# A change to a kernel

A Trainium2 kernel in raw Bass. Each change is traced through the code before it is run; then its result is given, and at the end why.

## The inputs

From the reference program:

~~~python
kernel_name = 'mk_seq_preln_d1_jaxref_r8_34bab7'
~~~

The reference program's inputs, by name, type and shape:

~~~text
L0_attn_x: float32 [2, 2048, 128]
L0_attn_in_W: float32 [128, 128]
L0_attn_in_b: float32 [128]
L0_attn_log_dt: float32 [128]
L0_attn_C: float32 [128, 32, 2]
L0_attn_log_A_real: float32 [128, 32]
L0_attn_A_imag: float32 [128, 32]
L0_attn_D_skip: float32 [128]
L0_attn_glu_W: float32 [256, 128]
L0_attn_glu_b: float32 [256]
L0_attn_out_W: float32 [128, 128]
L0_attn_out_b: float32 [128]
L0_ffn_router_w: float32 [128, 14]
L0_ffn_rms_w: float32 [14, 128]
L0_ffn_w1: float32 [14, 128, 256]
L0_ffn_w2: float32 [14, 256, 128]
L0_ffn_rms_w_s: float32 [2, 128]
L0_ffn_w1_s: float32 [2, 128, 256]
L0_ffn_w2_s: float32 [2, 256, 128]
~~~

## The kernel

This version passes the check below. Parts that the changes do not touch are left out, as marked.

~~~python
from contextlib import ExitStack
import numpy as np
import concourse.bass as bass
from concourse import mybir
F32 = mybir.dt.float32
U32 = mybir.dt.uint32
ALU = mybir.AluOpType
ACT = mybir.ActivationFunctionType
AX = mybir.AxisListType
P = 128
LN_EPS = 1e-5
RMS_EPS = 1.1920929e-07
# ... lines 13 to 19 left out
def build_kernel(nc, x, in_w, in_b, log_dt, c_par, log_a, a_imag, d_skip, glu_w, glu_b,
                 out_w, out_b, router_w, rms_w, w1, w2, rms_ws, w1s, w2s, out):
    B, L, D = x.shape
    N = a_imag.shape[1]
    NT = B * L // P
    NC = L // P
    NPAIR = D // 2
    NG, HG = 4, D // 4
    PG = HG // 2
    NX = D // 4
    E, ES, HID = w1.shape[0], w1s.shape[0], w1.shape[2]
    EA, HC = E + ES, HID // P
    TOKENS = B * L
    ROUTES = 2 * TOKENS
    STEP = 6
    NBLK = -(-(ROUTES // P + E - 1) // STEP) * STEP
    UNROLL = 2 * STEP
    LOOPS = (NBLK - STEP) // UNROLL
    LOADS = NBLK - STEP + UNROLL
    RB = TOKENS // P + 1
    NULL = E * RB
    NROW = (NULL + 1) * P
# ... lines 42 to 52 stand in the diff
        def sb(name, shape, dt=F32):
            return ctx.enter_context(nc.sbuf_tensor(name, shape, dt))
        def sem(name):
            return ctx.enter_context(nc.semaphore(name))
        bank = [ctx.enter_context(nc.psum_tensor(f"bank{i}", [P, 512], F32)) for i in range(8)]
        x_sb = sb("x_sb", [P, NT, D])
        xn = sb("xn", [P, NT, D])
# ... lines 60 to 63 left out
        area = sb("area", [P, 13312])
        v2_flat = v2[:].rearrange("p q s -> p (q s)")
# ... lines 66 to 79 left out
        y_sb = xn
        w1_sb = v1_flat[:, 4096:8192].rearrange("p (e m) -> p e m", e=EA)
        w2_sb = v1_flat[:, 0:4096].rearrange("p (e c d) -> p e c d", e=EA, c=HC)
        h0T = v2_flat[:, 0:4096]
# ... lines 84 to 97 stand in the diff
        exch = sb("exch", [P, P])
        srow = sb("srow", [P, 1])
        halfpi = sb("halfpi", [P, 1])
        mhalf = sb("mhalf", [P, NT])
        inb_bc = sb("inb_bc", [P, D])
        outb_bc = sb("outb_bc", [P, D])
        glub = sb("glub", [P, 2])
        dskip = sb("dskip", [HG, NG])
        wnat = v2[:, NPAIR - 4:NPAIR, :]
        wT = sb("wT", [P, 4, P])
# ... lines 108 to 131 left out
        stats = sb("stats", [P, NT, 6])
        mv = sb("mv", [P, NT, 2])
        ve = sb("ve", [P, NT])
        vars2 = sb("vars2", [P, CH, 2, 4])
# ... lines 136 to 149 stand in the diff
        rw = sb("rw", [P, E])
# ... lines 151 to 159 stand in the diff
        ptab = sb("ptab", [P, E], U32)
        xs_dram = nc.dram_tensor("xs_dram", [NROW, ROW], F32, kind="Internal")
        y_dram = nc.dram_tensor("y_dram", [ROUTES, D], F32, kind="Internal")
        ab_dram = nc.dram_tensor("ab_dram", [D, 2 * N], F32, kind="Internal")
        kp_dram = nc.dram_tensor("kp_dram", [D, 256], F32, kind="Internal")
# ... lines 165 to 170 left out
        dve_step = sem("dve_step")
# ... lines 172 to 174 left out
        abb_in = [sem(f"abb_in{g}") for g in range(NG)]
        abb_used = sem("abb_used")
        turns_ready = sem("turns_ready")
        psin_ready = sem("psin_ready")
        inv_ready = sem("inv_ready")
# ... lines 180 to 186 stand in the diff
        xn_act = sem("xn_act")
        wT_ps = sem("wT_ps")
        wT_ready = sem("wT_ready")
# ... lines 190 to 210 left out
        t0_ps = sem("t0_ps")
# ... lines 212 to 227 left out
        ew2_in = sem("ew2_in")
# ... lines 229 to 232 left out
        yT_ready = sem("yT_ready")
        ag_ps = sem("ag_ps")
        sg_ready = sem("sg_ready")
# ... lines 236 to 250 stand in the diff
        rank_ps = sem("rank_ps")
        pos_ready = sem("pos_ready")
        sh_ps = sem("sh_ps")
        sh_ready = sem("sh_ready")
        so_ps = sem("so_ps")
        so_added = sem("so_added")
        rows_out = sem("rows_out")
        xs_in = [sem(f"xs_in{z}") for z in range(UNROLL)]
# ... lines 259 to 359 left out
        def _(pool):
            g_ = nc.gpsimd
            steps = [0]
            def link(ins):
                steps[0] += 1
                ins.then_inc(pool_step, 1)
                pool.wait_ge(pool_step, steps[0])
# ... lines 367 to 439 left out
            g_.engine_nop().then_inc(q_ready, 1)
# ... lines 441 to 443 left out
            power(2)
            power(3)
# ... lines 446 to 461 stand in the diff
                link(g_.tensor_tensor(x_sb[:, rows], x_sb[:, rows], xn[:, rows], ALU.add))
                g_.tensor_tensor(x_sb[:, rows], x_sb[:, rows], outb_bc[:].unsqueeze(1).broadcast_to([P, 8, D]),
                                 ALU.add).then_inc(r0_ready, 1)
            pool.wait_ge(v1_dve, NG)
            pool.wait_ge(v1_pool, NG)
            g_.memset(area[:, 8192:12288], 0.0).then_inc(sbd_zero, 1)
            pool.wait_ge(scan_half, 1)
            for b in range(B):
                weigh_states(g_, link, b, 0, HALF).then_inc(mul_pool, 1)
# ... lines 471 to 503 stand in the diff
                                        in_=yb[:, z, :], in_offset=None, bounds_check=last_row,
                                        oob_is_err=False).then_inc(yb_out[z], 16)
# ... lines 506 to 508 left out
            with pool.Fori(0, LOOPS) as it:
                for z in range(UNROLL):
                    pool.wait_ge(yb_ready, it * UNROLL + (STEP + z + 1 + 2))
                    g_.sem_inc(pool_turn, 1)
                    send_block(z % STEP)
        @block.vector
        def _(dve):
            v = nc.vector
            steps = [0]
            def link(ins):
                steps[0] += 1
                ins.then_inc(dve_step, 1)
                dve.wait_ge(dve_step, steps[0])
# ... lines 522 to 666 left out
            for b in range(B):
                link(weigh_states(v, link, b, HALF, NC - 1))
                v.engine_nop().then_inc(mul_ready, 1)
            dve.wait_ge(sbd_zero, 1)
            for b in range(B):
                for k in (1, 3):
                    for r in range(2):
                        dst, src = state_copy(k, r, b, HALF, NC - 1)
                        last = v.tensor_copy(dst, src)
            last.then_inc(sbd_dve, 1)
            for i in range(1, 8, 2):
# ... lines 678 to 783 stand in the diff
            link(v.tensor_scalar(nb[0:1], nb[0:1], MAGIC, None, ALU.add))
            link(v.tensor_scalar(nb[0:1], nb[0:1], -MAGIC, None, ALU.add))
            link(v.tensor_tensor_scan(cnb[0:1], ones[0:1, 0:E], nb[0:1], 0.0, ALU.mult, ALU.add))
# ... lines 787 to 793 stand in the diff
            link(v.tensor_scalar(etab[0:1, :], esum[:, 0:NBLK + STEP], float(HID), None, ALU.mult))
# ... lines 795 to 801 stand in the diff
                r = dve.value_load(etab[0:1, bass.ds(at, 1)], min_val=0, max_val=(E - 1) * HID)
                v.tensor_copy(wc[:, z % STEP], v1_flat.rearrange("p (w m) -> p w m", w=2)[:, :, bass.ds(r, HID)]).then_inc(wc_ready, 1)
            dve.wait_ge(w1_ready, CH)
# ... lines 805 to 812 stand in the diff
                dve.wait_ge(yb_ps, n + 4)
                v.tensor_copy(ybi[:, z:z + 1].bitcast(U32), xs[:, row, D:D + 1].bitcast(U32))
# ... lines 815 to 819 left out
            with dve.Fori(0, LOOPS) as it:
# ... lines 821 to 826 stand in the diff
                link(v.tensor_tensor(x_sb[:, rows], x_sb[:, rows], yl[:, rows, 0:D], ALU.add))
                v.tensor_tensor(x_sb[:, rows], x_sb[:, rows], yl[:, rows, D:2 * D], ALU.add).then_inc(sum_ready, 1)
        @block.scalar
        def _(act):
            a = nc.scalar
            steps = [0]
            def link(ins):
                steps[0] += 1
                ins.then_inc(act_step, 1)
                act.wait_ge(act_step, steps[0])
# ... lines 837 to 844 left out
            act.dma_start(rw[:], router_w).then_inc(rms_in, 16)
            act.dma_start(dskip[:], d_skip.rearrange("(g p) -> p g", p=HG), allow_slow_non_contiguous=True).then_inc(b_in, 16)
            def evict_xnT(i):
# ... lines 848 to 850 left out
                a.copy(xnT[:, i % 2, :], bank[i % 2][:]).then_inc(xnT_ready, 1)
            act.wait_ge(const_ready, 1)
# ... lines 853 to 859 stand in the diff
                a.activation(mag[:, g].rearrange("p (h n) -> p h n", h=HG), abb[g][:, :, 0:N], ACT.Exp,
                             scale=srow[:, 0:1]).then_inc(mag_ready, 1)
            def sines(g):
                act.wait_ge(arg_ready, g + 1)
                a.activation(trig[:, g % 2, 1], trig[:, g % 2, 1], ACT.Sin, scale=TWO_PI)
                a.activation(trig[:, g % 2, 0], trig[:, g % 2, 0], ACT.Sin, scale=-TWO_PI,
                             bias=halfpi[:]).then_inc(trig_ready, 1)
# ... lines 867 to 879 left out
            def normalise_x(g):
                act.wait_ge(scaled, 1)
                for i in range(8 * g, 8 * g + 8):
                    last = a.activation(xn[:, i, :], x_sb[:, i, :], ACT.Identity, bias=nmr[:, i:i + 1],
                                        scale=rstd[:, i:i + 1])
# ... lines 885 to 924 left out
            for b in range(B):
                act.wait_ge(mul_ready, b + 1)
                for k in (0, 2):
                    for r in range(2):
                        dst, src = state_copy(k, r, b, HALF, NC - 1)
# ... lines 930 to 936 left out
            for c in range(HC):
                act.dma_start(w2_sb[:, 0:E, c], w2.rearrange("e (c p) d -> c p e d", c=HC)[c]).then_inc(ew2_in, 16)
                act.dma_start(w2_sb[:, E:EA, c], w2s.rearrange("e (c p) d -> c p e d", c=HC)[c]).then_inc(ew2_in, 16)
            act.wait_ge(t0_ps, 4)
# ... lines 941 to 943 left out
            for i in range(0, 8, 2):
                act.wait_ge(yq_ps, i + 1)
                a.copy(y_tiles(i), bank[i][:].rearrange("p (x k c) -> p c x k", x=4, k=4)).then_inc(y_ready, 1)
            def copy_yT(c):
# ... lines 948 to 994 stand in the diff
                act.wait_ge(xt_ps, n + 1)
                act.wait_ge(hid_ps, n + 1)
                a.copy(xsT[:, z % 3], bank[z % 2][:, 0:P]).then_inc(xt_ready, 1)
            def silu(n, z):
                act.wait_ge(hid_ps, n + 4)
                act.wait_ge(yb_ps, n + 1)
                a.activation(act_sb[:, z % 3], bank[2 + z % 2][:, 0:HID], ACT.Silu).then_inc(act_ready, 1)
# ... lines 1002 to 1009 left out
            with act.Fori(0, LOOPS) as it:
# ... lines 1011 to 1016 stand in the diff
            pe.wait_ge(const_ready, 1)
# ... lines 1018 to 1021 left out
            tr(bank[5][:, 0:EA], rmsn[:], ident[0:EA, 0:EA]).then_inc(wT_ps, 1)
# ... lines 1023 to 1116 left out
            for i in range(8):
                pe.wait_ge(yq_ready, i + 1)
                for q in range(4):
                    last = tr(bank[i][:, P * q:P * q + P], yq[:, 512 * i + P * q:512 * i + P * q + P], ident[:])
                last.then_inc(yq_ps, 1)
# ... lines 1122 to 1136 stand in the diff
                pe.wait_ge(aT_ready, c + 1)
                if c:
                    pe.wait_ge(x2_ready, c)
                for q in range(4):
                    last = mm(bank[4][:, P * q:P * q + P], aT[:, c % 2, P * q:P * q + P], wT[:, 3, :], start=True, stop=True)
                last.then_inc(o_ps, 1)
            def turn_h0(c):
                pe.wait_ge(h0_ready, c + 1)
                if c:
                    pe.wait_ge(hT_ready, c)
                for q in range(4):
                    last = tr(bank[5][:, P * q:P * q + P], hx[:, 4 * c + q, 0, 0:D], ident[:])
# ... lines 1149 to 1212 stand in the diff
                tr(bank[z % 2][:, 0:P], xs[:, z % UNROLL, 0:D], ident[:]).then_inc(xt_ps, 1)
            def first_matrix(n, z):
# ... lines 1215 to 1237 left out
            with pe.Fori(0, LOOPS) as it:
                for z in range(UNROLL):
# ... lines 1240 to 1245 stand in the diff
def kernel(**inputs):
    import concourse.bacc as bacc
# ... lines 1248 to 1258 left out
~~~

## The check

Each version is built for the chip and then run in the instruction-level simulator with its race detector on. The run must end, and the outputs must be finite and agree with the reference within bounds. A version can fail by a data race, a semaphore race, a deadlock, NaN or inf, wrong values, a read of memory that it has not written, or a refusal by the build. The simulator fills memory that was never written with NaN and refuses most reads of bytes that still belong to an earlier tile.

## Change 1, to the kernel above

~~~diff
--- before.py
+++ after.py
@@ -42,11 +42,13 @@
     ROW = D + 2
     NOWHERE = 1 << 20
     CH = NT // 4
-    EARLY = 1
-    BATCH = [(0, 3 * CH // 8), (3 * CH // 8, CH)]
-    RANKS = 4 * E * BATCH[0][1]
+    TILES = 4
+    RSQRT_SEED = float(0x5F1FFFF9)
+    SH_FIRST, SH_LOOP = 20, 2
+    SH_BANKS = (0, 2, 3, 4, 5)
     T0_ORDER = (0, 1, 3, 2)
     HALF = NC // 2
+    assert SH_FIRST + SH_LOOP * LOOPS == NT
     assert (NBLK - STEP) % UNROLL == 0 and (B, L, D, N) == (2, 2048, 128, 32) and (E, ES, HID) == (14, 2, 256)
     ctx = ExitStack()
     with ctx:
@@ -84,14 +86,22 @@
         yT = v2_flat[:, 4096:5120].rearrange("p (z m) -> p z m", z=2)
         aT = v2_flat[:, 5120:6144].rearrange("p (z m) -> p z m", z=2)
         sg = v2_flat[:, 6144:7168].rearrange("p (z m) -> p z m", z=2)
+        ga = v2_flat[:, 7168:8192].rearrange("p (z m) -> p z m", z=2)
         hx = area[:, 0:NT * 2 * ROW].rearrange("p (i k c) -> p i k c", i=NT, k=2)
-        ysh = xn[:].rearrange("p i d -> p (i d)").rearrange("p (z e m) -> p z e m", z=2, e=ES * HC)
         u_flat = u[:].rearrange("p h c -> p (h c)")
-        rt = [u_flat[:, 448 * i:448 * i + 448] for i in range(9)]
+        lg, lgm, gt = [u_flat[:, 64 * i:64 * i + TILES * E].rearrange("p (i e) -> p i e", e=E) for i in range(3)]
+        oh, sel = [u_flat[:, 192 + 128 * i:192 + 128 * i + 2 * TILES * E].rearrange("p (k i e) -> p k i e", k=2, e=E)
+                   for i in range(2)]
+        seen, upto, first = [u_flat[:, 448 + 128 * i:448 + 128 * i + (TILES + 1) * E].rearrange("p (e i) -> p e i", e=E)
+                             for i in range(3)]
+        best = u_flat[:, 896:896 + 8 * TILES].rearrange("p (i n) -> p i n", i=TILES)
+        which = u_flat[:, 960:960 + 8 * TILES].bitcast(U32).rearrange("p (i n) -> p i n", i=TILES)
+        esum, bsum = [u_flat[0:1, 1024 + 128 * i:1024 + 128 * i + LOADS] for i in range(2)]
         xs = area[:, NT * 2 * ROW:NT * 2 * ROW + UNROLL * ROW].rearrange("p (z c) -> p z c", z=UNROLL)
-        xsT = v2_flat[:, 0:384].rearrange("p (z c) -> p z c", z=3)
-        act_sb = v2_flat[:, 384:1152].rearrange("p (z c) -> p z c", z=3)
-        yb = v2_flat[:, 1152:1152 + STEP * D].rearrange("p (z c) -> p z c", z=STEP)
+        xsT = area[:, 9880:10264].rearrange("p (z c) -> p z c", z=3)
+        act_sb = area[:, 10264:11032].rearrange("p (z c) -> p z c", z=3)
+        yb = area[:, 11032:11032 + STEP * D].rearrange("p (z c) -> p z c", z=STEP)
+        ysh = area[:, 11800:12824].rearrange("p (z e m) -> p z e m", z=2, e=ES * HC)
         wc = v2_flat[:, 5120:8192].rearrange("p (z w c) -> p z w c", z=STEP, w=2)
         yl = area[:, 0:8192].rearrange("p (i m) -> p i m", i=NT)
         ident = sb("ident", [P, P])
@@ -136,14 +146,15 @@
         root0 = sb("root0", [P, CH, 2, 4])
         roott = sb("roott", [P, CH, 2, 4])
         roots = sb("roots", [P, CH, 2, 4])
+        shift = sb("shift", [P, CH, 4])
+        glubh = sb("glubh", [P, 1])
         rs0 = sb("rs0", [P, NT])
         rs1 = sb("rs1", [P, NT])
         rstd = sb("rstd", [P, NT])
         nmr = sb("nmr", [P, NT])
         upper = sb("upper", [P, P])
         ones = sb("ones", [P, P])
-        rank_w = sb("rank_w", [P, 448])
-        first = sb("first", [P, NT * E])
+        iota_e = sb("iota_e", [P, E])
         region = sb("region", [P, E])
         blk = sb("blk", [P, LOADS])
         xinit = sb("xinit", [P, ROW])
@@ -151,9 +162,11 @@
         rmsn = sb("rmsn", [EA, P])
         rmsT = sb("rmsT", [P, EA])
         ybi = sb("ybi", [P, STEP])
-        col = [sb(f"col{i}", [P, NT]) for i in range(8)]
+        less = sb("less", [P, TILES])
+        e2 = sb("e2", [P, TILES])
+        total = sb("total", [P, TILES])
+        gsum = sb("gsum", [P, TILES])
         e14 = [sb(f"e14_{i}", [P, E]) for i in range(4)]
-        m12 = sb("m12", [P, NT, 2])
         pos = sb("pos", [P, 2, NT], U32)
         etab = sb("etab", [P, NBLK + STEP], U32)
         btab = sb("btab", [P, LOADS], U32)
@@ -180,7 +193,6 @@
         var_ready = sem("var_ready")
         rs_ready = sem("rs_ready")
         btab_ready = sem("btab_ready")
-        m12_zero = sem("m12_zero")
         pads_out = sem("pads_out")
         xn_ready = sem("xn_ready")
         scaled = sem("scaled")
@@ -236,15 +248,16 @@
         aT_ready = sem("aT_ready")
         o_ps = sem("o_ps")
         x2_ready = sem("x2_ready")
-        q2_ready = sem("q2_ready")
         scale_ready = sem("scale_ready")
+        ga_ready = sem("ga_ready")
         h0_ready = sem("h0_ready")
         ids_ready = sem("ids_ready")
         hx_ready = sem("hx_ready")
         hT_ps = sem("hT_ps")
         hT_ready = sem("hT_ready")
         r_ps = sem("r_ps")
-        rstd_ready = sem("rstd_ready")
+        count_ps = sem("count_ps")
+        iota_ready = sem("iota_ready")
         lg_ready = sem("lg_ready")
         ex_ready = sem("ex_ready")
         m_ready = sem("m_ready")
@@ -446,16 +459,11 @@
             link(g_.memset(ones[:], 1.0))
             link(g_.affine_select(out=upper[:], in_=ones[:], compare_op=ALU.is_gt, fill=0.0,
                                   base=0, pattern=[[1, P]], channel_multiplier=-1))
-            g_.iota(rank_w[:], pattern=[[0, NT], [-1, E]], base=E, channel_multiplier=0,
-                    allow_small_or_imprecise_dtypes=True)
+            g_.iota(iota_e[:], pattern=[[1, E]], base=0, channel_multiplier=0, allow_small_or_imprecise_dtypes=True)
             g_.iota(region[:], pattern=[[RB * P, E]], base=0, channel_multiplier=0,
                     allow_small_or_imprecise_dtypes=True)
             g_.iota(blk[:], pattern=[[1, LOADS]], base=0, channel_multiplier=0,
-                    allow_small_or_imprecise_dtypes=True)
-            g_.memset(m12[:], 0.0).then_inc(m12_zero, 1)
-            link(g_.memset(first[:], 1.0))
-            for lo, hi in BATCH:
-                link(g_.memset(first[:, 4 * E * lo:4 * E * hi].rearrange("p (e i) -> p e i", e=E)[:, :, 0:1], 0.0))
+                    allow_small_or_imprecise_dtypes=True).then_inc(iota_ready, 1)
             for g in range(4):
                 rows = slice(8 * g, 8 * g + 8)
                 pool.wait_ge(*((xn_ready, g + 1) if g < 3 else (xn_act, 1)))
@@ -471,33 +479,19 @@
             pool.wait_ge(yq_ps, 8)
             ids = hx[:, :, :, D:D + 1].bitcast(U32).rearrange("p i k o -> p i (k o)")
             g_.iota(ids, pattern=[[2 * P, NT], [1, 2]], base=0, channel_multiplier=2).then_inc(ids_ready, 1)
-            def send_rows(lo, hi):
-                for i in range(lo, hi):
+            pool.wait_ge(t0_ps, NG)
+            g_.iota(seen[:, :, 0], pattern=[[RB, E]], base=0, channel_multiplier=0, allow_small_or_imprecise_dtypes=True)
+            link(g_.memset(first, 1.0))
+            g_.memset(first[:, :, 0:1], 0.0).then_inc(iota_ready, 1)
+            pool.wait_ge(ids_ready, 1)
+            for c in range(CH):
+                pool.wait_ge(hx_ready, c + 1)
+                pool.wait_ge(pos_ready, c + 1)
+                for i in range(TILES * c, TILES * c + TILES):
                     for k in range(2):
                         pool.indirect_dma_start(out=xs_dram.ap(), out_offset=bass.IndirectOffsetOnAxis(ap=pos[:, k, i:i + 1], axis=0),
                                                 in_=hx[:, i, k, :], in_offset=None, bounds_check=NROW - 1,
                                                 oob_is_err=False).then_inc(rows_out, 16)
-            for c in range(CH):
-                if c == CH - 1:
-                    pool.wait_ge(ids_ready, 1)
-                    pool.wait_ge(hx_ready, BATCH[0][1])
-                    pool.wait_ge(pos_ready, 1)
-                    send_rows(0, EARLY)
-                pool.wait_ge(q2_ready, c + 1)
-                src, r0, tmp = vars2[:, c], root0[:, c], roott[:, c]
-                link(tt(r0, src, mhalf[:, 0:8].rearrange("p (a i) -> p a i", a=2), ALU.pow))
-                link(tt(tmp, r0, r0, ALU.mult))
-                link(tt(tmp, tmp, src, ALU.mult))
-                link(ts(tmp, tmp, -0.5, 1.5, ALU.mult, ALU.add))
-                link(tt(roots[:, c], r0, tmp, ALU.mult))
-                g_.engine_nop().then_inc(scale_ready, 1)
-                k = slice(4 * c, 4 * c + 4)
-                link(tt(rstd[:, k], roots[:, c, 0], roots[:, c, 1], ALU.mult))
-                tt(rstd[:, k], rstd[:, k], vars2[:, c, 0], ALU.mult).then_inc(rstd_ready, 1)
-            send_rows(EARLY, 4 * BATCH[0][1])
-            pool.wait_ge(hx_ready, CH)
-            pool.wait_ge(pos_ready, 2)
-            send_rows(4 * BATCH[1][0], NT)
             last_row = pool.to_reg(ROUTES - 1)
             def send_block(z):
                 pool.indirect_dma_start(out=y_dram.ap(), out_offset=bass.IndirectOffsetOnAxis(ap=ybi[:, z:z + 1].bitcast(U32), axis=0),
@@ -678,106 +672,145 @@
                 dve.wait_ge(yq_ps, i + 1)
                 v.tensor_copy(y_tiles(i), bank[i][:].rearrange("p (x k c) -> p c x k", x=4, k=4)).then_inc(y_dve, 1)
             def glu(c):
+                dve.wait_ge(ga_ready, c + 1)
                 dve.wait_ge(sg_ready, c + 1)
                 if c >= 2:
                     dve.wait_ge(o_ps, c - 1)
-                v.scalar_tensor_tensor(out=aT[:, c % 2], in0=bank[2][:], scalar=glub[:, 0:1], in1=sg[:, c % 2],
+                v.scalar_tensor_tensor(out=aT[:, c % 2], in0=sg[:, c % 2], scalar=1.0, in1=ga[:, c % 2],
                                        op0=ALU.add, op1=ALU.mult).then_inc(aT_ready, 1)
-            def residual(c):
-                rows = x_sb[:, 4 * c:4 * c + 4]
-                dve.wait_ge(o_ps, c + 1)
-                ins = v.tensor_tensor(rows, bank[4][:].rearrange("p (i d) -> p i d", i=4), rows, ALU.add)
-                link(ins)
-                v.engine_nop().then_inc(x2_ready, 1)
-                for i in range(4 * c, 4 * c + 4):
-                    last = v.bn_stats(stats[:, i, :], x_sb[:, i, :])
-                link(last)
-                for i in range(4 * c, 4 * c + 4):
-                    last = v.bn_aggr(mv[:, i, :], stats[:, i, :])
-                link(last)
-                v.tensor_scalar(vars2[:, c, 1], mv[:, 4 * c:4 * c + 4, 1], LN_EPS, None, ALU.add)
-                link(v.tensor_scalar(vars2[:, c, 0], mv[:, 4 * c:4 * c + 4, 1], 1.0 + RMS_EPS, RMS_EPS * LN_EPS,
-                                     ALU.mult, ALU.add))
-                v.engine_nop().then_inc(q2_ready, 1)
-            def normalise(c):
-                dve.wait_ge(scale_ready, c + 1)
-                for i in range(4 * c, 4 * c + 4):
-                    last = v.tensor_scalar(hx[:, i, 0, 0:D], x_sb[:, i, :], mv[:, i, 0:1], roots[:, c, 0, i - 4 * c:i - 4 * c + 1],
-                                           ALU.subtract, ALU.mult)
-                last.then_inc(h0_ready, 1)
-            def te(a):
-                return a.rearrange("p (i e) -> p i e", e=E)
-            def tb(a):
-                return a.unsqueeze(2).broadcast_to([P, a.shape[1], E])
-            ei = "p (e i) -> p e i"
+            def over_experts(a):
+                return a.unsqueeze(2).broadcast_to([P, TILES, E])
             after, nb, cnb, wgt = [x_[:] for x_ in e14]
-            def batch(b):
-                bt = slice(4 * BATCH[b][0], 4 * BATCH[b][1])
-                return bt, [a_[:, E * bt.start:E * bt.stop] for a_ in rt], [c_[:, bt] for c_ in col]
-            def choose_experts(b):
-                bt, (lg, gt, oh1, oh2, sc, p2, _, _, _), (mx, _, _, m2_, r1, _, _, _) = batch(b)
-                rank = rank_w[:, 0:E * (bt.stop - bt.start)]
-                dve.wait_ge(m12_zero, 1)
-                dve.wait_ge(r_ps, b + 1)
-                dve.wait_ge(rstd_ready, BATCH[b][1])
-                link(v.tensor_tensor(te(lg), te(bank[6 + b][:, 0:E * (bt.stop - bt.start)]), tb(rstd[:, bt]), ALU.mult))
-                link(v.tensor_reduce(mx, te(lg), AX.X, ALU.max))
-                def choose(best, values, out_):
-                    link(v.tensor_tensor(te(sc), te(values), tb(best), ALU.is_equal))
-                    link(v.tensor_tensor(sc, sc, rank, ALU.mult))
-                    link(v.tensor_reduce(r1, te(sc), AX.X, ALU.max))
-                    return v.tensor_tensor(te(out_), te(sc), tb(r1), ALU.is_equal)
-                link(choose(mx, lg, oh1))
-                link(v.scalar_tensor_tensor(out=p2, in0=oh1, scalar=-3e38, in1=lg, op0=ALU.mult, op1=ALU.add))
-                link(v.tensor_reduce(m2_, te(p2), AX.X, ALU.max))
-                link(choose(m2_, p2, oh2))
-                v.tensor_tensor(p2, oh1, oh2, ALU.add).then_inc(m_ready, 1)
-                v.tensor_tensor(te(lg), te(lg), tb(mx), ALU.subtract)
-                v.tensor_tensor(m12[:, bt, 1], m2_, mx, ALU.subtract).then_inc(lg_ready, 1)
-            def place_routes(b):
-                bt, (_, gt, oh1, oh2, _, _, cntT, incl, slot), (mx, z1, m1_, _, _, gs, _, _) = batch(b)
-                n = E * (bt.stop - bt.start)
-                dve.wait_ge(rank_ps, b + 1)
-                link(v.tensor_copy(cntT.rearrange(ei, e=E), te(bank[6 + b][:, 0:n]).rearrange("p i e -> p e i")))
-                link(v.tensor_tensor_scan(incl, first[:, E * bt.start:E * bt.stop], cntT, 0.0, ALU.mult, ALU.add))
-                before = region[:] if b == 0 else after
-                link(v.tensor_tensor(cntT, incl, cntT, ALU.subtract))
-                link(v.tensor_tensor(cntT.rearrange(ei, e=E), cntT.rearrange(ei, e=E), before.unsqueeze(2).broadcast_to([P, E, n // E]), ALU.add))
-                v.tensor_tensor(after, before, incl.rearrange(ei, e=E)[:, :, n // E - 1], ALU.add)
-                link(v.tensor_tensor(te(slot), te(bank[6][:, RANKS:RANKS + n]), cntT.rearrange(ei, e=E).rearrange("p e i -> p i e"), ALU.add))
-                link(v.tensor_tensor(oh1, oh1, slot, ALU.mult))
-                link(v.tensor_tensor(oh2, oh2, slot, ALU.mult))
-                v.tensor_reduce(mx, te(oh1), AX.X, ALU.add)
-                link(v.tensor_reduce(z1, te(oh2), AX.X, ALU.add))
-                v.tensor_copy(pos[:, 0, bt], mx)
-                link(v.tensor_copy(pos[:, 1, bt], z1))
-                dve.wait_ge(ex_ready, b + 1)
-                v.tensor_tensor(m1_, m12[:, bt, 0], m12[:, bt, 1], ALU.add)
-                link(v.tensor_reduce(z1, te(gt), AX.X, ALU.add))
-                link(v.scalar_tensor_tensor(out=gs, in0=z1, scalar=1e-9, in1=m1_, op0=ALU.mult, op1=ALU.add))
-                link(v.reciprocal(gs, gs))
-                for k in range(2):
-                    last = v.tensor_tensor(hx[:, bt, k, D + 1], m12[:, bt, k], gs, ALU.mult)
-                last.then_inc(pos_ready, 1)
+            def done(ins):
+                steps[0] += 1
+                ins.then_inc(dve_step, 1)
+                return steps[0]
+            def need(step):
+                dve.wait_ge(dve_step, step)
+            def chunk_step(c, r):
+                norm, routes = c < CH, r >= 0
+                if norm:
+                    k = slice(TILES * c, TILES * c + TILES)
+                    src, y0, tmp, root = vars2[:, c], root0[:, c], roott[:, c], roots[:, c]
+                if routes:
+                    kr = slice(TILES * r, TILES * r + TILES)
+                    dve.wait_ge(r_ps, r + 1)
+                    a = done(v.tensor_tensor(lg, bank[1][:, 0:TILES * E].rearrange("p (i e) -> p i e", e=E),
+                                             over_experts(rstd[:, kr]), ALU.mult))
+                    need(a)
+                    for i in range(TILES):
+                        last = v.max(best[:, i, :], lg[:, i, :])
+                    a = done(last)
+                if norm:
+                    dve.wait_ge(o_ps, c + 1)
+                    b = done(v.tensor_tensor(x_sb[:, k], bank[4][:].rearrange("p (i d) -> p i d", i=TILES), x_sb[:, k], ALU.add))
+                if routes:
+                    need(a)
+                    for i in range(TILES):
+                        last = v.max_index(which[:, i, :], best[:, i, :], lg[:, i, :])
+                    a = done(last)
+                if norm:
+                    need(b)
+                    for i in range(TILES * c, TILES * c + TILES):
+                        last = v.bn_stats(stats[:, i, :], x_sb[:, i, :])
+                    b = done(last)
+                    v.engine_nop().then_inc(x2_ready, 1)
+                if routes:
+                    if r:
+                        dve.wait_ge(ex_ready, r)
+                    v.tensor_tensor(less[:], best[:, :, 1], best[:, :, 0], ALU.subtract)
+                    v.tensor_tensor(lgm, lg, over_experts(best[:, :, 0]), ALU.subtract).then_inc(lg_ready, 1)
+                    need(a)
+                    chosen = which[:, :, 0:2].rearrange("p i k -> p k i").unsqueeze(3).broadcast_to([P, 2, TILES, E])
+                    a = done(v.tensor_tensor(oh, iota_e[:].unsqueeze(1).unsqueeze(1).broadcast_to([P, 2, TILES, E]), chosen,
+                                             ALU.is_equal))
+                if norm:
+                    need(b)
+                    for i in range(TILES * c, TILES * c + TILES):
+                        last = v.bn_aggr(mv[:, i, :], stats[:, i, :])
+                    b = done(last)
+                if routes:
+                    need(a)
+                    a = done(v.tensor_tensor(seen[:, :, 1:TILES + 1].rearrange("p e i -> p i e"), oh[:, 0], oh[:, 1], ALU.add))
+                if norm:
+                    need(b)
+                    v.tensor_scalar(vars2[:, c, 1], mv[:, k, 1], LN_EPS, None, ALU.add)
+                    b = done(v.tensor_scalar(vars2[:, c, 0], mv[:, k, 1], 1.0 + RMS_EPS, RMS_EPS * LN_EPS, ALU.mult, ALU.add))
+                if routes:
+                    need(a)
+                    a = done(v.tensor_tensor_scan(upto.rearrange("p e i -> p (e i)"), first.rearrange("p e i -> p (e i)"),
+                                                  seen.rearrange("p e i -> p (e i)"), 0.0, ALU.mult, ALU.add))
+                if norm:
+                    need(b)
+                    b = done(v.tensor_scalar(y0.bitcast(U32), src.bitcast(U32), -0.5, RSQRT_SEED, ALU.mult, ALU.add))
+                if routes:
+                    need(a)
+                    v.tensor_copy(seen[:, :, 0], upto[:, :, TILES]).then_inc(m_ready, 1)
+                if norm:
+                    need(b)
+                    b = done(v.scalar_tensor_tensor(out=tmp, in0=src, scalar=-0.703952253, in1=y0, op0=ALU.mult, op1=ALU.mult))
+                    need(b)
+                    b = done(v.tensor_tensor(tmp, tmp, y0, ALU.mult))
+                    need(b)
+                    b = done(v.scalar_tensor_tensor(out=y0, in0=tmp, scalar=1.68191391, in1=y0, op0=ALU.add, op1=ALU.mult))
+                if routes:
+                    dve.wait_ge(rank_ps, r + 1)
+                    slot = bank[7][:, 0:TILES * E].rearrange("p (i e) -> p i e", e=E).unsqueeze(1).broadcast_to([P, 2, TILES, E])
+                    a = done(v.tensor_tensor(sel, oh, slot, ALU.mult))
+                if norm:
+                    need(b)
+                    b = done(v.tensor_tensor(tmp, src, y0, ALU.mult))
+                if routes:
+                    need(a)
+                    with nc.allow_low_precision(reason="the sums are whole numbers"):
+                        v.tensor_reduce(pos[:, :, kr], sel, AX.X, ALU.add)
+                if norm:
+                    need(b)
+                    b = done(v.tensor_tensor(tmp, tmp, y0, ALU.mult))
+                if routes:
+                    dve.wait_ge(ex_ready, r + 1)
+                    a = done(v.tensor_reduce(total[:], gt, AX.X, ALU.add))
+                if norm:
+                    need(b)
+                    b = done(v.tensor_scalar(root, tmp, 0.375, -1.25, ALU.mult, ALU.add))
+                if routes:
+                    need(a)
+                    a = done(v.scalar_tensor_tensor(out=gsum[:], in0=total[:], scalar=1e-9, in1=e2[:], op0=ALU.mult, op1=ALU.add))
+                if norm:
+                    need(b)
+                    b = done(v.tensor_tensor(root, root, tmp, ALU.mult))
+                if routes:
+                    need(a)
+                    a = done(v.tensor_scalar(gsum[:], gsum[:], 1.0, None, ALU.add))
+                if norm:
+                    need(b)
+                    b = done(v.scalar_tensor_tensor(out=root, in0=root, scalar=1.875, in1=y0, op0=ALU.add, op1=ALU.mult))
+                if routes:
+                    need(a)
+                    a = done(v.reciprocal(hx[:, kr, 0, D + 1], gsum[:]))
+                if norm:
+                    need(b)
+                    v.scalar_tensor_tensor(out=shift[:, c], in0=mv[:, k, 0], scalar=-1.0, in1=root[:, 0],
+                                           op0=ALU.mult, op1=ALU.mult).then_inc(scale_ready, 1)
+                    b = done(v.tensor_tensor(rstd[:, k], root[:, 0], root[:, 1], ALU.mult))
+                if routes:
+                    need(a)
+                    v.tensor_tensor(hx[:, kr, 1, D + 1], hx[:, kr, 0, D + 1], e2[:], ALU.mult).then_inc(pos_ready, 1)
+                if norm:
+                    need(b)
+                    need(done(v.tensor_tensor(rstd[:, k], rstd[:, k], src[:, 0], ALU.mult)))
             dve.wait_ge(yq_ps, 8)
-            for i in range(CH + 2):
+            dve.wait_ge(iota_ready, 2)
+            for i in range(CH + 1):
                 if i < CH:
                     glu(i)
-                if 0 <= i - 1 < CH:
-                    residual(i - 1)
-                if 0 <= i - 2 < CH:
-                    normalise(i - 2)
-                if i == CH - 2:
-                    choose_experts(0)
-                if i == CH - 1:
-                    place_routes(0)
-            def add_shared(c):
-                dve.wait_ge(so_ps, c + 1)
-                rows = x_sb[:, 4 * c:4 * c + 4]
-                v.tensor_tensor(rows, bank[4 + c % 2][:].rearrange("p (i d) -> p i d", i=4), rows,
-                                ALU.add).then_inc(so_added, 1)
-            choose_experts(1)
-            place_routes(1)
+                chunk_step(i, i - 1)
+            def add_shared(u_, from_bank):
+                dve.wait_ge(so_ps, u_ + 1)
+                row = x_sb[:, bass.ds(u_, 1), :].rearrange("p i d -> p (i d)")
+                v.tensor_tensor(row, bank[from_bank][:, 0:D], row, ALU.add).then_inc(so_added, 1)
+            dve.wait_ge(count_ps, 1)
+            link(v.tensor_copy(after[0:1], bank[1][0:1, 0:E]))
             v.tensor_copy(ptab[0:1], after[0:1])
             link(v.tensor_tensor(nb[0:1], after[0:1], region[0:1], ALU.subtract))
             link(v.tensor_scalar(nb[0:1], nb[0:1], 1.0 / P, (P - 1) / P - 0.5 + 1.0 / (2 * P), ALU.mult, ALU.add))
@@ -787,7 +820,6 @@
             link(v.tensor_scalar(wgt[0:1], nb[0:1], -1.0, float(RB), ALU.mult, ALU.add))
             link(v.tensor_scalar(wgt[0:1, E - 1:E], nb[0:1, E - 1:E], 0.0, float(2 * NULL), ALU.mult, ALU.add))
             ended = v2_flat[0:1, 5120:5120 + LOADS * E].rearrange("p (b e) -> p b e", e=E)
-            esum, bsum = rt[4][0:1, 0:LOADS], rt[5][0:1, 0:LOADS]
             link(v.tensor_tensor(ended, cnb[0:1].unsqueeze(1).broadcast_to([1, LOADS, E]),
                                  blk[0:1, :].unsqueeze(2).broadcast_to([1, LOADS, E]), ALU.is_le))
             link(v.tensor_reduce(esum, ended[:, :, 0:E - 1], AX.X, ALU.add))
@@ -795,7 +827,8 @@
             link(v.tensor_tensor(ended, ended, wgt[0:1].unsqueeze(1).broadcast_to([1, LOADS, E]), ALU.mult))
             link(v.tensor_reduce(bsum, ended, AX.X, ALU.add))
             link(v.tensor_tensor(bsum, bsum, blk[0:1, :], ALU.add))
-            v.tensor_scalar(btab[0:1, :], bsum, float(NULL), None, ALU.min).then_inc(btab_ready, 1)
+            link(v.tensor_scalar(btab[0:1, :], bsum, float(NULL), None, ALU.min))
+            v.engine_nop().then_inc(btab_ready, 1)
             dve.wait_ge(o_ps, CH)
             v.engine_nop().then_inc(yb_ready, 2)
             def fetch_weights(at, z):
@@ -805,8 +838,8 @@
             dve.wait_ge(ew2_in, 16 * 2 * HC)
             for z in range(STEP - 1):
                 fetch_weights(z, z)
-            for c in range(CH):
-                add_shared(c)
+            for u_ in range(SH_FIRST):
+                add_shared(u_, SH_BANKS[u_ % len(SH_BANKS)])
             def finish_block(n, z):
                 row = z % UNROLL
                 z = z % STEP
@@ -821,6 +854,8 @@
                 for z in range(UNROLL):
                     dve.wait_ge(yb_out[z % STEP], it * (16 * UNROLL // STEP) + 16 * (1 + z // STEP))
                     finish_block(it * UNROLL + (STEP + z), STEP + z)
+                    if z % (UNROLL // SH_LOOP) == 4:
+                        add_shared(it * SH_LOOP + (SH_FIRST + z // (UNROLL // SH_LOOP)), 7)
             for c in range(CH):
                 rows = slice(4 * c, 4 * c + 4)
                 dve.wait_ge(y_in[c], 16)
@@ -853,7 +888,8 @@
             act.wait_ge(ab_ready, 1)
             a.activation(mag128[:], ab[:, 0, :], ACT.Exp, scale=float(P))
             act.wait_ge(wT_ps, 1)
-            a.copy(wT[:].rearrange("p c m -> p (c m)"), bank[4][:]).then_inc(wT_ready, 1)
+            a.copy(wT[:, 0:3].rearrange("p c m -> p (c m)"), bank[4][:, 0:3 * P])
+            a.activation(wT[:, 3], bank[4][:, 3 * P:4 * P], ACT.Copy, scale=0.5).then_inc(wT_ready, 1)
             a.copy(rmsT[:], bank[5][:, 0:EA]).then_inc(rms_ready, 1)
             def magnitude(g):
                 act.wait_ge(abb_in[g], 16)
@@ -948,47 +984,57 @@
                 act.wait_ge(yT_ps, c + 1)
                 if c >= 2:
                     act.wait_ge(ag_ps, c - 1)
-                a.copy(yT[:, c % 2], bank[c % 2][:]).then_inc(yT_ready, 1)
+                a.copy(yT[:, c % 2], bank[0][:]).then_inc(yT_ready, 1)
             def gate_glu(c):
                 act.wait_ge(ag_ps, c + 1)
                 if c >= 2:
                     act.wait_ge(aT_ready, c - 1)
-                a.activation(sg[:, c % 2], bank[3][:], ACT.Sigmoid, bias=glub[:, 1:2]).then_inc(sg_ready, 1)
-            def exp_logits(b):
-                act.wait_ge(m12_zero, 1)
-                act.wait_ge(lg_ready, b + 1)
-                lo, hi = 4 * BATCH[b][0], 4 * BATCH[b][1]
-                chosen = m12[:, lo:hi].rearrange("p i k -> p (i k)")
-                a.activation(chosen, chosen, ACT.Exp)
-                a.activation(rt[1][:, E * lo:E * hi], rt[0][:, E * lo:E * hi], ACT.Exp).then_inc(ex_ready, 1)
+                a.activation(ga[:, c % 2], bank[2][:], ACT.Identity, bias=glub[:, 0:1]).then_inc(ga_ready, 1)
+                a.activation(sg[:, c % 2], bank[3][:], ACT.Tanh, bias=glubh[:], scale=0.5).then_inc(sg_ready, 1)
+            def normalise(c):
+                act.wait_ge(scale_ready, c + 1)
+                k = slice(4 * c, 4 * c + 4)
+                for i in range(4):
+                    last = a.activation(hx[:, 4 * c + i, 0, 0:D], x_sb[:, 4 * c + i, :], ACT.Identity,
+                                        bias=shift[:, c, i:i + 1], scale=roots[:, c, 0, i:i + 1])
+                last.then_inc(h0_ready, 1)
+                act.wait_ge(h0_ready, c + 1)
+                a.copy(hx[:, k, 1, 0:D], hx[:, k, 0, 0:D]).then_inc(hx_ready, 1)
+            def copy_h0T(c):
+                act.wait_ge(hT_ps, c + 1)
+                a.copy(h0T[:, 512 * c:512 * c + 512], bank[5][:]).then_inc(hT_ready, 1)
+            def exp_logits(c):
+                act.wait_ge(lg_ready, c + 1)
+                if c:
+                    act.wait_ge(pos_ready, c)
+                a.activation(e2[:], less[:], ACT.Exp)
+                a.activation(gt, lgm, ACT.Exp).then_inc(ex_ready, 1)
             copy_yT(0)
-            for i in range(CH + 3):
+            link(a.activation(glubh[:], glub[:, 1:2], ACT.Copy, scale=0.5))
+            gate_glu(0)
+            copy_yT(1)
+            for i in range(CH + 1):
+                if i + 1 < CH:
+                    gate_glu(i + 1)
+                if i + 2 < CH:
+                    copy_yT(i + 2)
+                if i:
+                    exp_logits(i - 1)
                 if i < CH:
-                    gate_glu(i)
-                if i + 1 < CH:
-                    copy_yT(i + 1)
-                if 0 <= i - 3 < CH:
-                    c = i - 3
-                    k = slice(4 * c, 4 * c + 4)
-                    act.wait_ge(h0_ready, c + 1)
-                    a.copy(hx[:, k, 1, 0:D], hx[:, k, 0, 0:D]).then_inc(hx_ready, 1)
-                    act.wait_ge(hT_ps, c + 1)
-                    a.copy(h0T[:, 512 * c:512 * c + 512], bank[5][:]).then_inc(hT_ready, 1)
-                if i == CH - 1:
-                    exp_logits(0)
-                if i < CH:
+                    normalise(i)
+                    copy_h0T(i)
                     if i == 0:
                         act.wait_ge(ew_in, 32)
                     for e in range(EA // CH * i, EA // CH * (i + 1)):
                         last = a.activation(w1_sb[:, e, :], w1_sb[:, e, :], ACT.Copy, scale=rmsT[:, e:e + 1])
                     last.then_inc(w1_ready, 1)
-            exp_logits(1)
-            for c in range(CH):
-                for e in range(ES * HC):
-                    act.wait_ge(sh_ps, 4 * c + e + 1)
-                    if c >= 2 and e == 0:
-                        act.wait_ge(so_ps, c - 1)
-                    a.activation(ysh[:, c % 2, e], bank[e][:], ACT.Silu).then_inc(sh_ready, 1)
+            def silu_shared(u_, z):
+                act.wait_ge(sh_ps, u_ + 1)
+                a.activation(ysh[:, z % 2].rearrange("p e m -> p (e m)"), bank[6][:], ACT.Silu).then_inc(sh_ready, 1)
+            for u_ in range(SH_FIRST):
+                if u_ >= 2:
+                    act.wait_ge(so_ps, u_ - 1)
+                silu_shared(u_, u_)
             a.nop().then_inc(xt_ready, 2)
             a.nop().then_inc(act_ready, 2)
             def copy_xsT(n, z):
@@ -1011,6 +1057,10 @@
                 for z in range(UNROLL):
                     copy_xsT(it * UNROLL + (STEP + z + 3), z + 3)
                     silu(it * UNROLL + (STEP + z + 2), z + 2)
+                    if z % (UNROLL // SH_LOOP) == 1:
+                        j = z // (UNROLL // SH_LOOP)
+                        act.wait_ge(so_ps, it * SH_LOOP + (SH_FIRST + j - 1))
+                        silu_shared(it * SH_LOOP + (SH_FIRST + j), j)
         @block.tensor
         def _(pe):
             mm, tr = nc.tensor.matmul, nc.tensor.transpose
@@ -1122,15 +1172,16 @@
             pe.wait_ge(y_ready, 4)
             pe.wait_ge(y_dve, 4)
             def turn_y(c):
-                if c >= 2:
-                    pe.wait_ge(yT_ready, c - 1)
+                if c:
+                    pe.wait_ge(yT_ready, c)
                 for q in range(4):
-                    last = tr(bank[c % 2][:, P * q:P * q + P], y_sb[:, 4 * c + q, :], ident[:])
+                    last = tr(bank[0][:, P * q:P * q + P], y_sb[:, 4 * c + q, :], ident[:])
                 last.then_inc(yT_ps, 1)
             def glu_products(c):
                 pe.wait_ge(yT_ready, c + 1)
                 if c:
-                    pe.wait_ge(aT_ready, c)
+                    pe.wait_ge(ga_ready, c)
+                    pe.wait_ge(sg_ready, c)
                 mm(bank[2][:], wT[:, 1, :], yT[:, c % 2], start=True, stop=True)
                 mm(bank[3][:], wT[:, 2, :], yT[:, c % 2], start=True, stop=True).then_inc(ag_ps, 1)
             def project_out(c):
@@ -1149,64 +1200,61 @@
                 last.then_inc(hT_ps, 1)
             def route(c):
                 pe.wait_ge(hT_ready, c + 1)
-                b = int(c >= BATCH[0][1])
-                for i in range(4 * c, 4 * c + 4):
-                    at = E * (i - 4 * BATCH[b][0])
-                    last = mm(bank[6 + b][:, at:at + E], h0T[:, P * i:P * i + P], rw[:], start=True, stop=True)
-                if c + 1 == BATCH[b][1]:
-                    last.then_inc(r_ps, 1)
-            def count_routes(b):
-                lo, hi = 4 * E * BATCH[b][0], 4 * E * BATCH[b][1]
-                pe.wait_ge(m_ready, b + 1)
-                if b:
-                    pe.wait_ge(pos_ready, b)
-                mm(bank[6 + b][:, 0:hi - lo], ones[:], rt[5][:, lo:hi], start=True, stop=True)
-                mm(bank[6][:, RANKS:RANKS + hi - lo], upper[:], rt[5][:, lo:hi], start=True, stop=True).then_inc(rank_ps, 1)
+                if c:
+                    pe.wait_ge(lg_ready, c)
+                for i in range(TILES):
+                    at = P * (TILES * c + i)
+                    last = mm(bank[1][:, E * i:E * i + E], h0T[:, at:at + P], rw[:], start=True, stop=True)
+                last.then_inc(r_ps, 1)
+            def count_routes(c):
+                pe.wait_ge(m_ready, c + 1)
+                if c:
+                    pe.wait_ge(pos_ready, c)
+                here = bank[7][:, 0:TILES * E]
+                mm(here, upper[:], seen[:, :, 1:TILES + 1].rearrange("p e i -> p i e"), start=True, stop=False)
+                mm(here, ones[:], upto[:, :, 0:TILES].rearrange("p e i -> p i e"), start=False, stop=True).then_inc(rank_ps, 1)
             turn_y(0)
-            for i in range(CH + 4):
+            glu_products(0)
+            turn_y(1)
+            for i in range(CH + 1):
                 if i < CH:
-                    glu_products(i)
+                    project_out(i)
                 if i + 1 < CH:
-                    turn_y(i + 1)
-                if 0 <= i - 1 < CH:
-                    project_out(i - 1)
-                if i == CH - 1:
-                    count_routes(0)
-                if 0 <= i - 3 < CH:
-                    turn_h0(i - 3)
-                if 0 <= i - 4 < CH:
-                    route(i - 4)
-            def shared_in(c):
+                    glu_products(i + 1)
+                if i:
+                    count_routes(i - 1)
+                if i + 2 < CH:
+                    turn_y(i + 2)
+                if i < CH:
+                    turn_h0(i)
+                    route(i)
+            pe.wait_ge(lg_ready, CH)
+            mm(bank[1][:, 0:E], ones[:], upto[:, :, TILES], start=True, stop=True).then_inc(count_ps, 1)
+            def shared_in(u_):
+                pe.wait_ge(sh_ready, u_)
                 for e in range(ES * HC):
-                    if c:
-                        pe.wait_ge(sh_ready, 4 * c - 4 + e + 1)
-                    mm(bank[e][:], w1_sb[:, E + e // HC, P * (e % HC):P * (e % HC) + P], h0T[:, 512 * c:512 * c + 512],
-                       start=True, stop=True).then_inc(sh_ps, 1)
-            def shared_out(c):
-                pe.wait_ge(sh_ready, 4 * c + 4)
-                if c == 0:
-                    pe.wait_ge(ew2_in, 16 * 2 * HC)
-                    pe.wait_ge(x2_ready, CH)
-                if c >= 2:
-                    pe.wait_ge(so_added, c - 1)
-                for q in range(4):
-                    for e in range(ES * HC):
-                        last = mm(bank[4 + c % 2][:, P * q:P * q + P], ysh[:, c % 2, e, P * q:P * q + P],
-                                  w2_sb[:, E + e // HC, e % HC, :], start=(e == 0), stop=(e == ES * HC - 1))
+                    last = mm(bank[6][:, P * e:P * e + P], w1_sb[:, E + e // HC, P * (e % HC):P * (e % HC) + P],
+                              h0T[:, bass.ds(u_ * P, P)], start=True, stop=True)
+                last.then_inc(sh_ps, 1)
+            def shared_out(u_, z, to_bank):
+                pe.wait_ge(sh_ready, u_ + 1)
+                for e in range(ES * HC):
+                    last = mm(bank[to_bank][:, 0:D], ysh[:, z % 2, e, :],
+                              w2_sb[:, E + e // HC, e % HC, :], start=(e == 0), stop=(e == ES * HC - 1))
                 last.then_inc(so_ps, 1)
             pe.wait_ge(w1_ready, CH)
+            pe.wait_ge(ew2_in, 16 * 2 * HC)
+            pe.wait_ge(x2_ready, CH)
             shared_in(0)
-            count_routes(1)
-            shared_in(1)
-            shared_out(0)
-            for c in range(1, CH):
-                if c + 1 < CH:
-                    shared_in(c + 1)
-                shared_out(c)
+            for u_ in range(SH_FIRST):
+                if u_ + 1 < SH_FIRST:
+                    shared_in(u_ + 1)
+                if u_ >= len(SH_BANKS):
+                    pe.wait_ge(so_added, u_ + 1 - len(SH_BANKS))
+                shared_out(u_, u_, SH_BANKS[u_ % len(SH_BANKS)])
             pe.nop().then_inc(hid_ps, 3)
             pe.nop().then_inc(yb_ps, 3)
-            pe.wait_ge(sh_ready, 4 * CH)
-            pe.wait_ge(so_added, CH)
+            pe.wait_ge(so_added, SH_FIRST)
             def turn_rows(n, loads, z):
                 pe.wait_ge(xs_in[z % UNROLL], loads)
                 pe.wait_ge(xt_ready, n + 1)
@@ -1240,6 +1288,12 @@
                     turn_rows(it * UNROLL + (STEP + z + 3), it * 16 + 16 * (1 + (STEP + z + 3) // UNROLL), STEP + z + 3)
                     first_matrix(it * UNROLL + (STEP + z + 2), z + 2)
                     second_matrix(it * UNROLL + (STEP + z), z)
+                    j = z // (UNROLL // SH_LOOP)
+                    if z % (UNROLL // SH_LOOP) == 0:
+                        shared_in(it * SH_LOOP + (SH_FIRST + j))
+                    if z % (UNROLL // SH_LOOP) == 3:
+                        pe.wait_ge(so_added, it * SH_LOOP + (SH_FIRST + j))
+                        shared_out(it * SH_LOOP + (SH_FIRST + j), j, 7)
 _INS = ['L0_attn_x', 'L0_attn_in_W', 'L0_attn_in_b', 'L0_attn_log_dt', 'L0_attn_C', 'L0_attn_log_A_real',
         'L0_attn_A_imag', 'L0_attn_D_skip', 'L0_attn_glu_W', 'L0_attn_glu_b', 'L0_attn_out_W', 'L0_attn_out_b',
         'L0_ffn_router_w', 'L0_ffn_rms_w', 'L0_ffn_w1', 'L0_ffn_w2', 'L0_ffn_rms_w_s', 'L0_ffn_w1_s', 'L0_ffn_w2_s']
~~~

### Trace

1. Hunks in order.
   - Constants: TILES=4, RSQRT_SEED, SH_FIRST=20, SH_LOOP=2, SH_BANKS.
   - Buffers: `lg`…`bsum` carved from `u_flat`; `xsT`, `act_sb`, `yb`, `ysh` moved into `area`; `ga` at v2 7168:8192; `shift`, `glubh`, `iota_e`, `less`, `e2`, `total`, `gsum` added; `rank_w`, `col`, `m12` and the `first` tensor dropped.
   - Semaphores: `m12_zero`, `q2_ready`, `rstd_ready` out; `ga_ready`, `count_ps`, `iota_ready` in.
   - Pool: fills `seen[:, :, 0]` and `first`, sends rows per chunk, root work removed.
   - DVE: `chunk_step` interleaves normalisation and routing; `add_shared` is per tile.
   - ACT: half-scaled wT[:,3], tanh gate, `normalise`, `exp_logits` per chunk, `silu_shared`.
   - PE: bank 0 for turn_y, bank 1 for logits, bank 7 for ranks, bank 6 for shared hidden values, 12 shared tiles moved into the loop.

2. Constants. NT=32, CH=8, NBLK=78, LOOPS=(78-6)/12=6, LOADS=84, RB=33, NULL=462. The assertion gives 20+2*6=32.
   `area`: hx ends at 32*260=8320, xs at 9880, xsT 10264, act_sb 11032, yb 11800, ysh 12824, within 13312. No overlap.
   `u_flat`: lg 0:56, lgm 64:120, gt 128:184, oh 192:304, sel 320:432, seen 448:518, upto 576:646, first 704:774, best 896:928, which 960:992, esum 1024:1108, bsum 1152:1236. All are disjoint and below the old 9*448=4032. SBUF use shrinks.

3. Does h0T (v2 0:4096) survive to the loop, where `shared_in` now reads it? The old xsT, act_sb and yb lay there, and all three have moved to `area`. `wc` starts at 5120 and `ended` spans 5120:6296. h0T stays intact. `ended` covers aT and part of sg; DVE writes it after count_ps, whose matmul follows every project_out, and MATMULs complete in order. sg and ga are read in `glu`, whose `aT_ready` each project_out waits for, so count_ps covers those reads too.

4. Who writes `seen[:, :, 0]` and `first` before the scan? Pool, after `yq_ps` 8 and `t0_ps` NG; `link` on the first memset separates it from the column-0 memset. That memset brings `iota_ready` to 2, and DVE has `dve.wait_ge(iota_ready, 2)`. `iota_e`, `region` and `blk` precede the increments on the same cores, so each core has finished its share. Closed.

5. Rank arithmetic. seen[e,0]=33e on each partition. The scan restarts where first=0, so upto[e,i] is 33e plus this partition's choices in tiles before i. The ones product gives 128*33e plus earlier counts, and `upper` (j>p) adds the rank within the tile. This equals region plus rank. `seen[:, :, 0]` then takes upto[:, :, 4], carrying the counts. The final product of upto[:, :, 4] is region plus total, the old `after`. The largest value is below 2^24.
   The two matmuls are start=True/stop=False then start=False/stop=True, alone in bank 7. No second group interrupts them.

6. Is the carry written before the next scan, with no `done` on it? It increments `m_ready`; PE waits for that before rank_ps r+1, and DVE waits rank_ps r+1 in the same chunk. Ordered. That wait also protects seen and upto from being overwritten while PE reads them.

7. Root. Seed bits are 0x5F1FFFF9 - bits/2. fp32 rounding of integers near 1e9 moves them by about 64 units, a relative 1e-5 that the following steps remove. First correction: y0*(1.6819-0.70395*x*y0²). Then t=x*y0² and y0*(1.875-1.25t+0.375t²), the third-order form. `need(b)` stands between dependent operations. shift=-mean*root0, and ACT computes root0*x+shift, as the old subtract-multiply did. Router scale is root0*root1*v0, unchanged.

8. Gate. sigmoid(z)=(tanh(z/2)+1)/2; glubh is half the bias, scale=0.5, and wT[:,3] carries the other half. DVE computes (sg+1)*ga. `glubh` is linked before gate_glu(0). Equal.
   Expert weights: gsum=1e-9*total+e2, then +1, reciprocal, and times e2 for the second. This equals the old formula with exp(0)=1.

9. Deadlock, chunk 0: turn_y(0), yT_ready 1, glu_products(0), ga/sg 1, aT_ready 1, project_out(0), o_ps 1, chunk_step(0,-1), scale_ready 1, normalise(0), turn_h0(0), hT_ready 1, route(0). ACT's gate_glu(1) needs ag_ps 2, which PE issues after project_out(0); fine.
   Middle trip i=1: PE count_routes(0) needs m_ready 1, which DVE reaches without ACT. turn_y(3) follows, ACT's copy_yT(3), then exp_logits(0), which frees DVE at `ex_ready` 1; then scale_ready 2 frees normalise(1). Last trip i=8: only count_routes(7), exp_logits(7) and chunk_step(8,7) remain. No cycle.

10. Buffer reuse. Bank 0: turn_y(c) waits yT_ready c. Banks 2/3: ga_ready and sg_ready c. Bank 4: x2_ready c, signalled after `need(b)` on the add that read it. Bank 1: route(c) waits lg_ready c, after lg was produced. Bank 7: pos_ready c. sg/ga slots: aT_ready c-1. e2/gt: pos_ready c. less/lgm: ex_ready r. Each is covered.

11. Shared tiles before the loop. shared_in(u) waits sh_ready u for bank 6; silu(u) waits so_ps u-1 for its ysh slot; shared_out(u>=5) waits so_added u-4, so tile u-5 has left its bank. Bank 1 is absent from SH_BANKS while DVE reads the counts. Four start=True matmuls in bank 6 clear bits, not data, per the Trainium skill's PSUM page, and none accumulates. Safe.

12. Shared tiles in the loop. it=0: U=20 at j=0, U=21 at j=1; it=5: 30 and 31. PE z=0 shared_in needs sh_ready U; ACT z=1 needs so_ps U-1; PE z=3 needs so_added U and sh_ready U+1; DVE z=4 adds. At PE z=9, so_added 21 comes from DVE z=4, which needs second_matrix at z=4, already issued. Parity of U equals parity of j. No cycle.
    Could bank 7 or 6 be a block bank? The bank in `second_matrix` is left out. The prelude of 2 on yb_ready suggests two output banks; the deciding line is not printed.

13. Operands. `oh`, `sel` and `pos` use three free dims; GpSimd touches no PSUM; `sel` has one PSUM input; the integer sum is inside allow_low_precision. v.max reads 14 values. The matmul output is flat 56 against a 4x14 moving pattern: counts agree, and whether the builder demands equal shapes is unstated.

14. Pool sends: chunk c waits hx_ready c+1 and pos_ready c+1, with ids waited. The 64 sends still total 1024 on rows_out. `pos` is written before later awaited DVE operations.

15. Weighing: no printed line yields a fault. The riskiest new access is `shared_out` into bank 7 inside the loop, closed by `pe.wait_ge(so_added, ...)`, with the unseen block banks as remainder. A pass is forecast.

Verdict before the run: it passes the check (chance of passing: 77 in 100).

### Result

The version passed the check. It also gave the right result on a Trainium2 chip.

## Why change 1 passed

A near version failed with a data race:

~~~text
PsumBankConflict: PSUM bank conflict (core 0): DVE READ(bank7) and the earlier PE WRITE(bank7) both use PSUM bank 7, partitions 0-31, and nothing orders them: the earlier instruction is PE instruction #648 and engine DVE is only synchronized with PE instructions through #647.
Prior Instruction I-4396 :  PE Matmult out=[dt.float32@bank7_set+64:[[512, 128], [1, 14]]] in=[dt.float32@u_set+580:[[4096, 128], [5, 14]], dt.float32@ones_set:[[128, 128], [1, 128]]] start_tensor_calc=True stop_tensor_calc=True tile_size=(128, 128) tile_position=(0, 0)  update:S[count_ps]++1
[cut]
~~~

From that version to this one:

~~~diff
--- before.py
+++ after.py
@@ -44,8 +44,7 @@
     CH = NT // 4
     TILES = 4
-    RSQRT_SEED = float(0x5F376908)
-    COUNTS = 64
+    RSQRT_SEED = float(0x5F1FFFF9)
     SH_FIRST, SH_LOOP = 20, 2
-    SH_BANKS = (0, 2, 3, 4, 5, 1)
+    SH_BANKS = (0, 2, 3, 4, 5)
     T0_ORDER = (0, 1, 3, 2)
     HALF = NC // 2
@@ -812,5 +811,5 @@
                 v.tensor_tensor(row, bank[from_bank][:, 0:D], row, ALU.add).then_inc(so_added, 1)
             dve.wait_ge(count_ps, 1)
-            link(v.tensor_copy(after[0:1], bank[7][0:1, COUNTS:COUNTS + E]))
+            link(v.tensor_copy(after[0:1], bank[1][0:1, 0:E]))
             v.tensor_copy(ptab[0:1], after[0:1])
             link(v.tensor_tensor(nb[0:1], after[0:1], region[0:1], ALU.subtract))
@@ -986,5 +985,5 @@
                 if c >= 2:
                     act.wait_ge(ag_ps, c - 1)
-                a.copy(yT[:, c % 2], bank[c % 2][:]).then_inc(yT_ready, 1)
+                a.copy(yT[:, c % 2], bank[0][:]).then_inc(yT_ready, 1)
             def gate_glu(c):
                 act.wait_ge(ag_ps, c + 1)
@@ -1230,5 +1229,6 @@
                     turn_h0(i)
                     route(i)
-            mm(bank[7][:, COUNTS:COUNTS + E], ones[:], upto[:, :, TILES], start=True, stop=True).then_inc(count_ps, 1)
+            pe.wait_ge(lg_ready, CH)
+            mm(bank[1][:, 0:E], ones[:], upto[:, :, TILES], start=True, stop=True).then_inc(count_ps, 1)
             def shared_in(u_):
                 pe.wait_ge(sh_ready, u_)
~~~

The easiest place to break is the last product of expert counts, which PE issues straight after its routing loop, while DVE may still be in `chunk_step(8, 7)`. In the near version it wrote `bank[7][:, COUNTS:COUNTS + E]` with no wait. DVE's read of `slot` in bank 7 waits only for `rank_ps`. The message agrees: the PE write at `bank7_set+64` carries `count_ps`, is #648, and DVE is synchronized only through #647. The reader is likely the `sel` multiply. Disjoint columns do not help. The message states the rule, and the Trainium skill's PSUM page gives it per bank and quadrant.

Here the product goes to `bank[1][:, 0:E]` behind `pe.wait_ge(lg_ready, CH)`. The eighth `lg_ready` comes after `need(a)` on the multiply that reads the logits from bank 1, so DVE's last earlier read of that bank is over. DVE reads the counts only after `dve.wait_ge(count_ps, 1)`. `SH_BANKS` omits bank 1, so no shared tile lands there during that copy. `turn_y` and `copy_yT` use bank 0.

The trace in hindsight. The forecast was right, but the trace never weighed the count product as a write. Step 10 covers bank 1 only through "route(c) waits lg_ready c"; the closing line `pe.wait_ge(lg_ready, CH)` is not quoted anywhere. Step 11 does give the reason bank 1 is absent from `SH_BANKS`.
Step 9, "which DVE reaches without ACT", is false: before `m_ready` 1, DVE passes `glu(1)`, which needs `ga_ready` 2 and `sg_ready` 2, and `r_ps` 1, which needs `hT_ready` 1, all from earlier ACT work. No cycle follows.
Step 15's "riskiest new access" is misplaced; the near run points at the count product.
Step 13 counts three free dims for `pos`, but the slice `pos[:, :, kr]` has two; the reduce's input `sel` has three. Nothing hangs on it.
Step 12's unseen block banks and step 13's flat output against a 4x14 pattern rested on unprinted facts; the pass settles both for this version.

To carry over. When a reduction or count matmul is added after a pipelined loop, find the other engine's last read of any column in its PSUM bank and quadrants, and require a wait that follows that read, which the wait for its input data need not do.
